# A change to a kernel

A Trainium2 kernel in Tile for eight cores. Each change is traced through the code before it is run; then its result is given, and at the end why.

## The inputs

The reference program's inputs, by name, type and shape, before any split over the cores:

~~~text
L0_attn_x: bfloat16 [2, 512, 512]
L0_attn_in_proj_w: bfloat16 [18560, 512]
L0_attn_conv_w: bfloat16 [10240, 1, 4]
L0_attn_conv_b: bfloat16 [10240]
L0_attn_dt_bias: bfloat16 [128]
L0_attn_A_log: bfloat16 [128]
L0_attn_D: bfloat16 [128]
L0_attn_norm_w: bfloat16 [8192]
L0_attn_out_proj_w: bfloat16 [512, 8192]
L0_ffn_W: bfloat16 [512, 512]
L0_ffn_b: bfloat16 [512]
L0_ffn_A: bfloat16 [16, 16, 512]
L0_ffn_B: bfloat16 [16, 512, 16]
L0_ffn_probs: bfloat16 [16]
~~~

## The kernel

This version passes the check below.

~~~python
import numpy as np
import ml_dtypes
from concourse import mybir, bass
import concourse.tile as tile
F = mybir.ActivationFunctionType
A = mybir.AluOpType
BF = mybir.dt.bfloat16
F32 = mybir.dt.float32
SH = ("core_a", "core_b", "hbm")
EPS = 1e-5
def input_shard_spec():
    return {
        "L0_attn_dt_bias": (SH,),
        "L0_attn_A_log": (SH,),
        "L0_attn_D": (SH,),
        "L0_attn_norm_w": (SH,),
        "L0_attn_out_proj_w": (None, SH),
    }
def _consts():
    i = np.arange(128)
    ident = (i[:, None] == i[None, :])
    t1 = (i[:, None] <= i[None, :])
    t2 = (i[:, None] > i[None, :])
    ones = np.ones((128, 128))
    m = np.arange(32)
    s0 = (m[None, :] == (i % 16)[:, None])
    s1 = ((m[None, :] - 16) == (i % 16)[:, None])
    c = np.concatenate([ident, t1, t2, ones, s0, s1], axis=1).astype(np.float32)
    h = np.arange(16)
    nd = -((i[:, None] % 16) == h[None, :]).astype(np.float32) * (i[:, None] < 48)
    nd = np.repeat(nd[:, :, None], 128, axis=2).reshape(128, 2048)
    mk = np.tile(np.where(i[:, None] > i[None, :], -1e37, 0.0), (1, 4))
    c = np.concatenate([c, mk.astype(np.float32)], axis=1)
    return c.astype(ml_dtypes.bfloat16), nd.astype(ml_dtypes.bfloat16)
def kernel(tc, ins, outs):
    nc = tc.nc
    V, S, G, T, SY = nc.vector, nc.scalar, nc.gpsimd, nc.tensor, nc.sync
    out = outs[0]
    x = ins["L0_attn_x"]
    W = ins["L0_attn_in_proj_w"]
    cwd = ins["L0_attn_conv_w"]
    cbd = ins["L0_attn_conv_b"]
    pid = SY.partition_id()
    cst_np, nd_np = _consts()
    cst_d = nc.inline_tensor(cst_np, name="cst_tab")
    nd_d = nc.inline_tensor(nd_np, name="nd_tab")
    GRP = [list(range(8))]
    with tc.sbuf_pool(name="sb", bufs=1) as sb, \
            tc.sbuf_pool(name="wk", bufs=2) as wk, \
            tc.psum_pool(name="ps", bufs=1) as ps:
        recv = [sb.tile([128, 1024], BF, name=f"recv{z}") for z in range(4)]
        every_t = sb.tile([128, 8, 512], BF, name="every")
        every = [every_t[z * 32:(z + 1) * 32] for z in range(4)]
        cc_cm = tc.collective(replica_groups=GRP, shared_outs=[r[:] for r in recv] + [every_t[:]], sems=8)
        cc = cc_cm.__enter__()
        def pmm(dt=F32, shape=(128, 512), tag="mm", bufs=3):
            return ps.tile(list(shape), dt, name="p_" + tag, tag=tag, bufs=bufs)
        cst = sb.tile([128, 1088], BF, name="cst")
        SY.dma_start(out=cst[:], in_=cst_d[:, :])
        ident, t1, t2, ones = (cst[:, k * 128:(k + 1) * 128] for k in range(4))
        mask4 = cst[:, 576:1088]
        sel = [cst[:, 512:544], cst[:, 544:576]]
        def stage():
            return wk.tile([128, 4, 512], BF, name="stg", tag="stg", bufs=4)
        xts = [stage(), stage()]
        for hf in range(2):
            for b in range(2):
                q = hf * 4 + b * 2
                S.dma_start(out=xts[hf][:, b * 2:b * 2 + 2, :], in_=x[b, hf * 256:(hf + 1) * 256, :].rearrange("(a p) d -> p a d", p=128))
        wsts = {}
        w0 = stage()
        SY.dma_start(out=w0[0:16, 2, :], in_=W[bass.ds(pid * 16 + 18432, 16), :])
        SY.dma_start(out=w0[:, 0:1, :], in_=W[bass.ds(pid * 128 + 16384, 128), :].rearrange("(a p) d -> p a d", p=128))
        SY.dma_start(out=w0[:, 1:2, :], in_=W[bass.ds(pid * 128 + 17408, 128), :].rearrange("(a p) d -> p a d", p=128))
        wsts.update({8: w0[:, 0], 9: w0[:, 1], 18: w0[:, 2]})
        for j, base in ((0, 8192), (10, 0)):
            for i in range(2):
                w = stage()
                SY.dma_start(out=w[:], in_=W[bass.ds(pid * 1024 + base + i * 512, 512), :].rearrange("(a p) d -> p a d", p=128))
                wsts.update({j + i * 4 + k: w[:, k] for k in range(4)})
        cw = sb.tile([128, 10, 4], BF, name="cw")
        SY.dma_start(out=cw[:, 0:8, :], in_=cwd[bass.ds(pid * 1024, 1024), :, :].rearrange("(a p) o k -> p a (o k)", p=128))
        SY.dma_start(out=cw[:, 8:9, :], in_=cwd[bass.ds(pid * 128 + 8192, 128), :, :].rearrange("(a p) o k -> p a (o k)", p=128))
        SY.dma_start(out=cw[:, 9:10, :], in_=cwd[bass.ds(pid * 128 + 9216, 128), :, :].rearrange("(a p) o k -> p a (o k)", p=128))
        cb = sb.tile([1, 1280], BF, name="cb")
        SY.dma_start(out=cb[0:1, 0:1024], in_=cbd[bass.ds(pid * 1024, 1024)].unsqueeze(0))
        SY.dma_start(out=cb[0:1, 1024:1152], in_=cbd[bass.ds(pid * 128 + 8192, 128)].unsqueeze(0))
        SY.dma_start(out=cb[0:1, 1152:1280], in_=cbd[bass.ds(pid * 128 + 9216, 128)].unsqueeze(0))
        small = sb.tile([128, 3, 16], BF, name="small")
        S.dma_start(out=small[:, 0, :], in_=ins["L0_attn_dt_bias"][:].partition_broadcast(128))
        S.dma_start(out=small[:, 1, :], in_=ins["L0_attn_A_log"][:].partition_broadcast(128))
        S.dma_start(out=small[:, 2, :], in_=ins["L0_attn_D"][:].partition_broadcast(128))
        drhs = [sb.tile([128, 2048], BF, name=f"drhs{i}") for i in range(2)]
        for i in range(2):
            S.dma_start(out=drhs[i][:], in_=nd_d[:, :])
        osts = []
        for i in range(2):
            o = stage()
            S.dma_start(out=o[:].rearrange("p (a x) c -> p a (x c)", a=2), in_=ins["L0_attn_out_proj_w"][i * 256:(i + 1) * 256, :].rearrange("(a p) c -> p a c", p=128))
            osts.append(o[:].rearrange("p (a x) c -> p a (x c)", a=2))
        nw8 = sb.tile([8, 128], BF, name="nw8")
        S.dma_start(out=nw8[:], in_=ins["L0_attn_norm_w"][:].rearrange("(a p) -> a p", p=128))
        fw = stage()
        S.dma_start(out=fw[:], in_=ins["L0_ffn_W"][:, :].rearrange("(a p) d -> p a d", p=128))
        fA = sb.tile([128, 2, 512], BF, name="fA")
        S.dma_start(out=fA[:], in_=ins["L0_ffn_A"][:, :, :].rearrange("e r d -> (e r) d").rearrange("(a p) d -> p a d", p=128))
        fB = sb.tile([128, 4, 16, 16], BF, name="fB")
        for a in range(4):
            S.dma_start(out=fB[:, a, :, :], in_=ins["L0_ffn_B"][:, a * 128:(a + 1) * 128, :].rearrange("e p r -> p e r"))
        fbias = sb.tile([1, 512], BF, name="fbias")
        S.dma_start(out=fbias[:], in_=ins["L0_ffn_b"][:].unsqueeze(0))
        probs = sb.tile([128, 16], BF, name="probs")
        S.dma_start(out=probs[:], in_=ins["L0_ffn_probs"][:].partition_broadcast(128))
        xr = sb.tile([32, 4, 512], BF, name="xr")
        for b in range(2):
            SY.dma_start(out=xr[b * 16:(b + 1) * 16, :, :], in_=x[b, :, :].rearrange("(z q p) d -> q p z d", q=8, p=16)[bass.ds(pid, 1), :, :, :].rearrange("q p z d -> (q p) z d"))
        mhalf = sb.tile([128, 1], F32, name="mhalf")
        V.memset(mhalf[:], -0.5)
        WT = sb.tile([128, 4, 2320], BF, name="WT")
        xnT = sb.tile([128, 4, 1024], BF, name="xnT")
        def w_transpose(tiles, width):
            n = len(tiles)
            p = pmm(BF, (128, 4, n * 128), "tp", 1)
            for j, e in enumerate(tiles):
                for kt in range(4):
                    T.transpose(p[:, kt, j * 128:j * 128 + width], wsts[e][0:width, kt * 128:(kt + 1) * 128], ident[0:width, 0:width])
            c0 = tiles[0] * 128
            V.tensor_copy(WT[:, :, c0:c0 + (n - 1) * 128 + width], p[:, :, 0:(n - 1) * 128 + width])
        def layernorm(dst, src, n):
            st = wk.tile([128, 6], F32, name="st")
            V.bn_stats(st[0:n, :], src)
            mv = wk.tile([128, 2], F32, name="mv")
            V.bn_aggr(mv[0:n, :], st[0:n, :])
            rs = wk.tile([128, 1], F32, name="rs")
            G.tensor_scalar(rs[0:n, :], mv[0:n, 1:2], EPS, None, op0=A.add)
            G.tensor_tensor(rs[0:n, :], rs[0:n, :], mhalf[0:n, :], op=A.pow)
            V.tensor_scalar(dst, src, mv[0:n, 0:1], rs[0:n, 0:1], op0=A.subtract, op1=A.mult)
        for qq in range(4):
            p = pmm(BF, (128, 4, 256), "tp", 1)
            for j in range(2):
                q = qq * 2 + j
                xn = wk.tile([128, 512], BF, name="xn")
                layernorm(xn[:], xts[q // 4][:, q % 4, :], 128)
                for kt in range(4):
                    T.transpose(p[:, kt, j * 128:(j + 1) * 128], xn[:, kt * 128:(kt + 1) * 128], ident)
            S.copy(xnT[:, :, qq * 256:(qq + 1) * 256], p[:])
        w_transpose([18], 16)
        pdt = pmm(F32, (128, 8, 16), "mm")
        for q in range(8):
            for kt in range(4):
                T.matmul(pdt[:, q, :], lhsT=xnT[:, kt, q * 128:(q + 1) * 128], rhs=WT[:, kt, 2304:2320], start=(kt == 0), stop=(kt == 3))
        dt = sb.tile([128, 8, 16], F32, name="dt")
        V.tensor_tensor(dt[:], pdt[:], small[:, 0:1, :].to_broadcast([128, 8, 16]), op=A.add)
        S.activation(dt[:], dt[:], F.Softplus)
        V.tensor_scalar(dt[:], dt[:], 0.0, 100.0, op0=A.max, op1=A.min)
        dtb = sb.tile([128, 8, 16], BF, name="dtb")
        V.tensor_copy(dtb[:], dt[:])
        negA = sb.tile([128, 16], F32, name="negA")
        S.activation(negA[:], small[:, 1, :], F.Exp)
        av = sb.tile([128, 8, 16], F32, name="av")
        V.scalar_tensor_tensor(av[:], dt[:], -1.0, negA[:].unsqueeze(1).to_broadcast([128, 8, 16]), op0=A.mult, op1=A.mult)
        def split3(dst3, src):
            V.tensor_copy(dst3[0], src)
            r = wk.tile([128, 8, 16], F32, name="r3", bufs=1)
            V.tensor_tensor(r[:], src, dst3[0], op=A.subtract)
            V.tensor_copy(dst3[1], r[:])
            r2 = wk.tile([128, 8, 16], F32, name="r4", bufs=1)
            V.tensor_tensor(r2[:], r[:], dst3[1], op=A.subtract)
            V.tensor_copy(dst3[2], r2[:])
        a3 = sb.tile([128, 3, 8, 16], BF, name="a3")
        split3([a3[:, i] for i in range(3)], av[:])
        pcum = pmm(F32, (128, 3, 128), "mm")
        for j, m in enumerate((t1, t2, ones)):
            for i in range(3):
                T.matmul(pcum[:, j, :], lhsT=m, rhs=a3[:, i].rearrange("p a b -> p (a b)"), start=(i == 0), stop=(i == 2))
        eAS = sb.tile([128, 3, 8, 16], F32, name="eAS")
        S.activation(eAS[:].rearrange("p c a b -> p c (a b)"), pcum[:], F.Exp)
        eASb = sb.tile([128, 3, 8, 16], BF, name="eASb")
        V.tensor_copy(eASb[:], eAS[:])
        acum = sb.tile([128, 8, 16], F32, name="acum")
        V.tensor_copy(acum[:].rearrange("p a b -> p (a b)"), pcum[:, 0, :])
        vt = wk.tile([128, 8, 16], F32, name="vt", bufs=1)
        V.scalar_tensor_tensor(vt[:], acum[:], 4.0, acum[:], op0=A.mult, op1=A.add)
        vd = wk.tile([128, 8, 16], F32, name="vd", bufs=1)
        V.tensor_tensor(vd[:], vt[:], acum[:], op=A.subtract)
        V.tensor_tensor(acum[:], vt[:], vd[:], op=A.subtract)
        pc = sb.tile([128, 8, 128], BF, name="pc")
        V.memset(pc[:], 0.0)
        V.memset(pc[:, :, 48:51], 1.0)
        split3([pc[:, :, i * 16:(i + 1) * 16] for i in range(3)], acum[:])
        dl = sb.tile([128, 8, 128], BF, name="dl")
        p = pmm(BF, (128, 8, 128), "tp", 1)
        for q in range(8):
            T.transpose(p[:, q, :], pc[:, q, :], ident)
        V.tensor_copy(dl[:], p[:])
        def drows(q):
            for i in range(3):
                SY.dma_start(out=drhs[q % 2][48 + i:49 + i, :], in_=dl[i * 16:(i + 1) * 16, q, :])
        for e in range(0, 18, 2):
            w_transpose([e, e + 1], 128)
        diag = sb.tile([128, 10, 4, 128], BF, name="diag")
        cwf = sb.tile([128, 10, 4], F32, name="cwf")
        V.tensor_copy(cwf[:], cw[:])
        for ct in range(10):
            for k in range(4):
                V.tensor_scalar(diag[:, ct, k, :], ident, cwf[:, ct, k:k + 1], None, op0=A.mult)
        DI = sb.tile([128, 16, 128], BF, name="DI")
        Df = sb.tile([128, 16], F32, name="Df")
        V.tensor_copy(Df[:], small[:, 2, :])
        for h in range(16):
            V.tensor_scalar(DI[:, h, :], ident, Df[:, h:h + 1], None, op0=A.mult)
        pn = pmm(BF, (128, 8), "tp", 1)
        T.transpose(pn[:], nw8[:], ident[0:8, 0:8])
        nw = sb.tile([128, 8], F32, name="nw")
        V.tensor_copy(nw[:], pn[:])
        oT = sb.tile([128, 8, 512], BF, name="oT")
        for ct in range(8):
            p = pmm(BF, (128, 512), "tp", 1)
            for a in range(4):
                T.transpose(p[:, a * 128:(a + 1) * 128], osts[a // 2][:, a % 2, ct * 128:(ct + 1) * 128], ident)
            V.tensor_scalar(oT[:, ct, :], p[:], nw[:, ct:ct + 1], None, op0=A.mult)
        BT = sb.tile([128, 2, 512], BF, name="BT")
        fBs = fB
        for a in range(4):
            V.tensor_tensor(fBs[:, a], fB[:, a], probs[:].unsqueeze(2).to_broadcast([128, 16, 16]), op=A.mult)
        for kk in range(2):
            p = pmm(BF, (128, 512), "tp", 1)
            for a in range(4):
                T.transpose(p[:, a * 128:(a + 1) * 128], fBs[:, a, kk * 8:(kk + 1) * 8, :].rearrange("p e r -> p (e r)"), ident)
            V.tensor_copy(BT[:, kk, :], p[:])
        wef = sb.tile([128, 4, 512], BF, name="wef")
        for d in range(4):
            p = pmm()
            for kk in range(2):
                T.matmul(p[:], lhsT=fA[:, kk, d * 128:(d + 1) * 128], rhs=BT[:, kk, :], start=(kk == 0), stop=False)
            for a in range(4):
                T.matmul(p[:, a * 128:(a + 1) * 128], lhsT=fw[:, a, d * 128:(d + 1) * 128], rhs=ident, start=False, stop=(a == 3))
            S.copy(wef[:, d, :], p[:])
        raw = sb.tile([128, 10, 2, 516], BF, name="raw")
        for ct in range(10):
            G.memset(raw[:, ct, :, 0:3], 0.0)
        hTs, sgs = {}, {}
        St = [sb.tile([128, 1024], BF, name=f"St{b}") for b in range(2)]
        def in_proj(hf, cts):
            for ct in cts:
                p = pmm()
                for kt in range(4):
                    T.matmul(p[:], lhsT=WT[:, kt, ct * 128:(ct + 1) * 128], rhs=xnT[:, kt, hf * 512:(hf + 1) * 512], start=(kt == 0), stop=(kt == 3))
                S.copy(raw[:, ct, :, 3 + hf * 256:3 + hf * 256 + 256], p[:].rearrange("p (b t) -> p b t", b=2))
        def conv(q):
            hf, b, zz = q // 4, (q % 4) // 2, q % 2
            z = hf * 2 + zz
            hTs[q] = wk.tile([128, 1280], BF, name="hT", tag="hT", bufs=4)
            for c0, n in ((8, 2), (0, 4), (4, 4)):
                p = pmm()
                T.matmul(p[:, 0:n * 128], lhsT=ones[0:1, :], rhs=cb[0:1, c0 * 128:(c0 + n) * 128], start=True, stop=False)
                for j in range(n):
                    for k in range(4):
                        T.matmul(p[:, j * 128:(j + 1) * 128], lhsT=raw[:, c0 + j, b, z * 128 + k:z * 128 + k + 128], rhs=diag[:, c0 + j, k, :], start=False, stop=(j == n - 1 and k == 3))
                S.activation(hTs[q][:, c0 * 128:(c0 + n) * 128], p[:, 0:n * 128], F.Silu)
        def gate(q):
            sgs[q] = wk.tile([128, 1024], BF, name="sg", tag="sg", bufs=4)
            for j in range(2):
                p = pmm()
                for kt in range(4):
                    T.matmul(p[:], lhsT=xnT[:, kt, q * 128:(q + 1) * 128], rhs=WT[:, kt, 1280 + j * 512:1280 + (j + 1) * 512], start=(kt == 0), stop=(kt == 3))
                S.activation(sgs[q][:, j * 512:(j + 1) * 512], p[:], F.Silu)
        def ssd(q, part):
            hf, b, zz = q // 4, (q % 4) // 2, q % 2
            z = hf * 2 + zz
            drows(q)
            p = pmm(BF, (128, 256), "tp", 1)
            for j in range(2):
                T.transpose(p[:, j * 128:(j + 1) * 128], hTs[q][:, 1024 + j * 128:1152 + j * 128], ident)
            bcT = wk.tile([128, 256], BF, name="bcT")
            V.tensor_copy(bcT[:], p[:])
            pg = pmm(F32, (128, 128), "mm")
            T.matmul(pg[:], lhsT=bcT[:, 0:128], rhs=bcT[:, 128:256], start=True, stop=True)
            gs = wk.tile([128, 128], BF, name="gs")
            V.tensor_copy(gs[:], pg[:])
            xdt = wk.tile([128, 16, 64], BF, name="xdt")
            hv = hTs[q][:, 0:1024].rearrange("p (h d) -> p h d", d=64)
            G.tensor_tensor(xdt[:], hv, dtb[:, q, :].unsqueeze(2).to_broadcast([128, 16, 64]), op=A.mult)
            M = wk.tile([128, 16, 128], BF, name="M")
            for g4 in range(4):
                pd = pmm(F32, (128, 512), "df", 2)
                T.matmul(pd[:], lhsT=dl[:, q, :], rhs=drhs[q % 2][:, g4 * 512:(g4 + 1) * 512], start=True, stop=False)
                T.matmul(pd[:], lhsT=ident, rhs=mask4, start=False, stop=True)
                e = wk.tile([128, 4, 128], BF, name="e", bufs=2)
                S.activation(e[:].rearrange("p a b -> p (a b)"), pd[:], F.Exp)
                V.tensor_tensor(M[:, g4 * 4:(g4 + 1) * 4, :], e[:], gs[:].unsqueeze(1).to_broadcast([128, 4, 128]), op=A.mult)
            g = wk.tile([128, 1024], BF, name="g")
            for j in range(2):
                py = pmm(F32, (128, 512), "y", 2)
                if z > 0:
                    po = pmm()
                    T.matmul(po[:], lhsT=bcT[:, 128:256], rhs=St[b][:, j * 512:(j + 1) * 512], start=True, stop=True)
                    tmp = wk.tile([128, 8, 64], BF, name="tmp")
                    V.tensor_tensor(tmp[:], po[:].rearrange("p (h d) -> p h d", d=64), eAS[:, 0, q, j * 8:(j + 1) * 8].unsqueeze(2).to_broadcast([128, 8, 64]), op=A.mult)
                    T.matmul(py[:], lhsT=ident, rhs=tmp[:].rearrange("p a b -> p (a b)"), start=True, stop=False)
                for h8 in range(8):
                    h = j * 8 + h8
                    T.matmul(py[:, h8 * 64:(h8 + 1) * 64], lhsT=DI[:, h, :], rhs=hTs[q][:, h * 64:(h + 1) * 64], start=(z == 0 and h8 == 0), stop=False)
                for h8 in range(8):
                    h = j * 8 + h8
                    T.matmul(py[:, h8 * 64:(h8 + 1) * 64], lhsT=M[:, h, :], rhs=xdt[:, h, :], start=False, stop=(h8 == 7))
                V.tensor_tensor(g[:, j * 512:(j + 1) * 512], py[:], sgs[q][:, j * 512:(j + 1) * 512], op=A.mult)
            if z < 3:
                xd2 = wk.tile([128, 16, 64], BF, name="xd2")
                G.tensor_tensor(xd2[:], xdt[:], eASb[:, 1, q, :].unsqueeze(2).to_broadcast([128, 16, 64]), op=A.mult)
                if z > 0:
                    ss = wk.tile([128, 16, 64], BF, name="ss", bufs=1)
                    G.tensor_tensor(ss[:], St[b][:].rearrange("p (h d) -> p h d", d=64), eASb[:, 2, q, :].unsqueeze(2).to_broadcast([128, 16, 64]), op=A.mult)
                for j in range(2):
                    po = pmm()
                    T.matmul(po[:], lhsT=hTs[q][:, 1024:1152], rhs=xd2[:, j * 8:(j + 1) * 8, :].rearrange("p a b -> p (a b)"), start=True, stop=True)
                    if z > 0:
                        V.tensor_tensor(St[b][:, j * 512:(j + 1) * 512], po[:], ss[:, j * 8:(j + 1) * 8, :].rearrange("p a b -> p (a b)"), op=A.add)
                    else:
                        V.tensor_copy(St[b][:, j * 512:(j + 1) * 512], po[:])
            sq = wk.tile([128, 1024], BF, name="sq", bufs=1)
            ssq = wk.tile([128, 1], F32, name="ssq")
            S.activation(sq[:], g[:], F.Square, accum_out=ssq[:])
            rr = wk.tile([128, 1], F32, name="rr")
            V.tensor_scalar(rr[:], ssq[:], 1.0 / 1024, EPS, op0=A.mult, op1=A.add)
            G.tensor_tensor(rr[:], rr[:], mhalf[:], op=A.pow)
            p = pmm(BF, (128, 8, 128), "tp", 1)
            for ct in range(8):
                T.transpose(p[:, ct, :], g[:, ct * 128:(ct + 1) * 128], ident)
            gT = wk.tile([128, 8, 128], BF, name="gT", bufs=1)
            V.tensor_copy(gT[:], p[:])
            po = pmm()
            for ct in range(8):
                T.matmul(po[:], lhsT=gT[:, ct, :], rhs=oT[:, ct, :], start=(ct == 0), stop=(ct == 7))
            S.activation(part[:, b, :], po[:], F.Copy, scale=rr[:])
        def finish(z, part):
            inc = cc.remote_dma_broadcast_einops(recv[z][:], part[:].rearrange("p b f -> p (b f)"), remote_sem=cc.sems[2 * z], rearrange="R (S p) f -> S (R p) f")
            cc.wait_inc(cc.sems[2 * z], inc, acquire=[recv[z][:]])
            p1 = pmm(F32, (32, 512), "mm")
            for b in range(2):
                T.matmul(p1[:], lhsT=sel[b], rhs=recv[z][:, b * 512:(b + 1) * 512], start=(b == 0), stop=(b == 1))
            x1 = wk.tile([32, 512], F32, name="x1", bufs=1)
            V.tensor_tensor(x1[:], p1[:], xr[:, z, :], op=A.add)
            xn2 = wk.tile([32, 512], BF, name="xn2")
            layernorm(xn2[:], x1[:], 32)
            p = pmm(BF, (128, 4, 32), "tp", 1)
            for kt in range(4):
                T.transpose(p[:, kt, :], xn2[:, kt * 128:(kt + 1) * 128], ident[0:32, 0:32])
            xt2 = wk.tile([128, 4, 32], BF, name="xt2")
            V.tensor_copy(xt2[:], p[:])
            p2 = pmm(F32, (32, 512), "mm")
            T.matmul(p2[:], lhsT=ones[0:1, 0:32], rhs=fbias[:], start=True, stop=False)
            for kt in range(4):
                T.matmul(p2[:], lhsT=xt2[:, kt, :], rhs=wef[:, kt, :], start=False, stop=(kt == 3))
            ob = sb.tile([32, 512], BF, name=f"ob{z}")
            V.tensor_tensor(ob[:], p2[:], x1[:], op=A.add)
            inc = cc.remote_dma_broadcast_einops(every[z], ob[:], remote_sem=cc.sems[2 * z + 1], repeat="R p f -> S p R f")
            cc.wait_inc(cc.sems[2 * z + 1], inc, acquire=[every[z]])
            for b in range(2):
                SY.dma_start(out=out[b, z * 128:(z + 1) * 128, :].rearrange("(r p) d -> p r d", p=16), in_=every_t[z * 32 + b * 16:z * 32 + (b + 1) * 16, :, :])
        for hf in range(2):
            in_proj(hf, [8, 9] + list(range(8)))
            for q in range(hf * 4, hf * 4 + 4):
                conv(q)
                gate(q)
            for zz in range(2):
                part = wk.tile([128, 2, 512], BF, name="part")
                for b in range(2):
                    ssd(hf * 4 + b * 2 + zz, part)
                finish(hf * 2 + zz, part)
        cc_cm.__exit__(None, None, None)
~~~

## The check

Each version is built for the chip and then run in the instruction-level simulator with its race detector on. The run must end, and the outputs must be finite and agree with the reference within bounds. A version can fail by a data race, a semaphore race, a deadlock, NaN or inf, wrong values, a read of memory that it has not written, or a refusal by the build. The simulator fills memory that was never written with NaN and refuses most reads of bytes that still belong to an earlier tile. Tile gives a tile its slot at its first write; tiles of one tag take their slots in the order in which the code first writes them, while other ready work may be reordered; a deadlock over slots is found when the kernel is built.

## Change 1, to the kernel above

~~~diff
--- before.py
+++ after.py
@@ -6,6 +6,7 @@
 A = mybir.AluOpType
 BF = mybir.dt.bfloat16
 F32 = mybir.dt.float32
+F16 = mybir.dt.float16
 SH = ("core_a", "core_b", "hbm")
 EPS = 1e-5
 def input_shard_spec():
@@ -25,13 +26,9 @@
     m = np.arange(32)
     s0 = (m[None, :] == (i % 16)[:, None])
     s1 = ((m[None, :] - 16) == (i % 16)[:, None])
-    c = np.concatenate([ident, t1, t2, ones, s0, s1], axis=1).astype(np.float32)
-    h = np.arange(16)
-    nd = -((i[:, None] % 16) == h[None, :]).astype(np.float32) * (i[:, None] < 48)
-    nd = np.repeat(nd[:, :, None], 128, axis=2).reshape(128, 2048)
-    mk = np.tile(np.where(i[:, None] > i[None, :], -1e37, 0.0), (1, 4))
-    c = np.concatenate([c, mk.astype(np.float32)], axis=1)
-    return c.astype(ml_dtypes.bfloat16), nd.astype(ml_dtypes.bfloat16)
+    tap = (np.arange(63)[None, :] == (i % 63)[:, None]) & (i < 126)[:, None]
+    c = np.concatenate([ident, t1, t2, ones, s0, s1, tap], axis=1).astype(np.float32)
+    return c.astype(ml_dtypes.bfloat16)
 def kernel(tc, ins, outs):
     nc = tc.nc
     V, S, G, T, SY = nc.vector, nc.scalar, nc.gpsimd, nc.tensor, nc.sync
@@ -41,12 +38,11 @@
     cwd = ins["L0_attn_conv_w"]
     cbd = ins["L0_attn_conv_b"]
     pid = SY.partition_id()
-    cst_np, nd_np = _consts()
-    cst_d = nc.inline_tensor(cst_np, name="cst_tab")
-    nd_d = nc.inline_tensor(nd_np, name="nd_tab")
+    cst_d = nc.inline_tensor(_consts(), name="cst_tab")
     GRP = [list(range(8))]
     with tc.sbuf_pool(name="sb", bufs=1) as sb, \
             tc.sbuf_pool(name="wk", bufs=2) as wk, \
+            tc.tile_pool(name="dr", bufs=1, space=bass.MemoryType.DRAM) as dr, \
             tc.psum_pool(name="ps", bufs=1) as ps:
         recv = [sb.tile([128, 1024], BF, name=f"recv{z}") for z in range(4)]
         every_t = sb.tile([128, 8, 512], BF, name="every")
@@ -55,13 +51,13 @@
         cc = cc_cm.__enter__()
         def pmm(dt=F32, shape=(128, 512), tag="mm", bufs=3):
             return ps.tile(list(shape), dt, name="p_" + tag, tag=tag, bufs=bufs)
-        cst = sb.tile([128, 1088], BF, name="cst")
-        SY.dma_start(out=cst[:], in_=cst_d[:, :])
+        cst = sb.tile([128, 640], BF, name="cst")
+        S.dma_start(out=cst[:, 0:639], in_=cst_d[:, :])
         ident, t1, t2, ones = (cst[:, k * 128:(k + 1) * 128] for k in range(4))
-        mask4 = cst[:, 576:1088]
         sel = [cst[:, 512:544], cst[:, 544:576]]
+        tapm = cst[:, 576:639]
         def stage():
-            return wk.tile([128, 4, 512], BF, name="stg", tag="stg", bufs=4)
+            return wk.tile([128, 4, 512], BF, name="stg", tag="stg", bufs=7)
         xts = [stage(), stage()]
         for hf in range(2):
             for b in range(2):
@@ -78,21 +74,33 @@
                 w = stage()
                 SY.dma_start(out=w[:], in_=W[bass.ds(pid * 1024 + base + i * 512, 512), :].rearrange("(a p) d -> p a d", p=128))
                 wsts.update({j + i * 4 + k: w[:, k] for k in range(4)})
-        cw = sb.tile([128, 10, 4], BF, name="cw")
-        SY.dma_start(out=cw[:, 0:8, :], in_=cwd[bass.ds(pid * 1024, 1024), :, :].rearrange("(a p) o k -> p a (o k)", p=128))
-        SY.dma_start(out=cw[:, 8:9, :], in_=cwd[bass.ds(pid * 128 + 8192, 128), :, :].rearrange("(a p) o k -> p a (o k)", p=128))
-        SY.dma_start(out=cw[:, 9:10, :], in_=cwd[bass.ds(pid * 128 + 9216, 128), :, :].rearrange("(a p) o k -> p a (o k)", p=128))
-        cb = sb.tile([1, 1280], BF, name="cb")
-        SY.dma_start(out=cb[0:1, 0:1024], in_=cbd[bass.ds(pid * 1024, 1024)].unsqueeze(0))
-        SY.dma_start(out=cb[0:1, 1024:1152], in_=cbd[bass.ds(pid * 128 + 8192, 128)].unsqueeze(0))
-        SY.dma_start(out=cb[0:1, 1152:1280], in_=cbd[bass.ds(pid * 128 + 9216, 128)].unsqueeze(0))
+        cwf_d = dr.tile([1281, 4], BF, name="cwf_d")
+        SY.dma_start(out=cwf_d[0:1024, :], in_=cwd[bass.ds(pid * 1024, 1024), :, :].rearrange("c o k -> c (o k)"))
+        SY.dma_start(out=cwf_d[1024:1152, :], in_=cwd[bass.ds(pid * 128 + 8192, 128), :, :].rearrange("c o k -> c (o k)"))
+        SY.dma_start(out=cwf_d[1152:1280, :], in_=cwd[bass.ds(pid * 128 + 9216, 128), :, :].rearrange("c o k -> c (o k)"))
+        Wd = sb.tile([128, 2, 21, 63], BF, name="Wd")
+        cwr = sb.tile([128, 21, 4], BF, name="cwr")
+        G.memset(cwr[:], 0.0)
+        for sh in range(2):
+            SY.dma_start(out=cwr[sh * 63:sh * 63 + 63, 0:20, 0:3], in_=cwf_d[0:1260, sh:sh + 3].rearrange("(g c) k -> c g k", c=63))
+            SY.dma_start(out=cwr[sh * 63:sh * 63 + 20, 20, 0:3], in_=cwf_d[1260:1280, sh:sh + 3])
+        for pr in range(2):
+            V.tensor_tensor(Wd[:, pr], tapm.unsqueeze(1).to_broadcast([128, 21, 63]), cwr[:, :, 2 * pr:2 * pr + 1].to_broadcast([128, 21, 63]), op=A.mult)
+        wdf = Wd[126:127, 0].rearrange("p g c -> p (g c)")
+        SY.dma_start(out=wdf[:, 0:1024], in_=cbd[bass.ds(pid * 1024, 1024)].unsqueeze(0))
+        SY.dma_start(out=wdf[:, 1024:1152], in_=cbd[bass.ds(pid * 128 + 8192, 128)].unsqueeze(0))
+        SY.dma_start(out=wdf[:, 1152:1280], in_=cbd[bass.ds(pid * 128 + 9216, 128)].unsqueeze(0))
+        R2 = []
+        for b in range(2):
+            r = sb.tile([128, 21, 260], BF, name=f"R2{b}")
+            G.memset(r[:], 1.0)
+            G.memset(r[:, :, 0:3], 0.0)
+            SY.dma_start(out=r[126:127, :, 0:3], in_=cst_d[0:1, 384:447].rearrange("o (g c) -> o g c", c=3))
+            R2.append(r)
         small = sb.tile([128, 3, 16], BF, name="small")
         S.dma_start(out=small[:, 0, :], in_=ins["L0_attn_dt_bias"][:].partition_broadcast(128))
         S.dma_start(out=small[:, 1, :], in_=ins["L0_attn_A_log"][:].partition_broadcast(128))
         S.dma_start(out=small[:, 2, :], in_=ins["L0_attn_D"][:].partition_broadcast(128))
-        drhs = [sb.tile([128, 2048], BF, name=f"drhs{i}") for i in range(2)]
-        for i in range(2):
-            S.dma_start(out=drhs[i][:], in_=nd_d[:, :])
         osts = []
         for i in range(2):
             o = stage()
@@ -120,7 +128,7 @@
         xnT = sb.tile([128, 4, 1024], BF, name="xnT")
         def w_transpose(tiles, width):
             n = len(tiles)
-            p = pmm(BF, (128, 4, n * 128), "tp", 1)
+            p = pmm(BF, (128, 4, n * 128), "tp", 2)
             for j, e in enumerate(tiles):
                 for kt in range(4):
                     T.transpose(p[:, kt, j * 128:j * 128 + width], wsts[e][0:width, kt * 128:(kt + 1) * 128], ident[0:width, 0:width])
@@ -136,7 +144,7 @@
             G.tensor_tensor(rs[0:n, :], rs[0:n, :], mhalf[0:n, :], op=A.pow)
             V.tensor_scalar(dst, src, mv[0:n, 0:1], rs[0:n, 0:1], op0=A.subtract, op1=A.mult)
         for qq in range(4):
-            p = pmm(BF, (128, 4, 256), "tp", 1)
+            p = pmm(BF, (128, 4, 256), "tp", 2)
             for j in range(2):
                 q = qq * 2 + j
                 xn = wk.tile([128, 512], BF, name="xn")
@@ -159,105 +167,79 @@
         S.activation(negA[:], small[:, 1, :], F.Exp)
         av = sb.tile([128, 8, 16], F32, name="av")
         V.scalar_tensor_tensor(av[:], dt[:], -1.0, negA[:].unsqueeze(1).to_broadcast([128, 8, 16]), op0=A.mult, op1=A.mult)
-        def split3(dst3, src):
-            V.tensor_copy(dst3[0], src)
-            r = wk.tile([128, 8, 16], F32, name="r3", bufs=1)
-            V.tensor_tensor(r[:], src, dst3[0], op=A.subtract)
-            V.tensor_copy(dst3[1], r[:])
-            r2 = wk.tile([128, 8, 16], F32, name="r4", bufs=1)
-            V.tensor_tensor(r2[:], r[:], dst3[1], op=A.subtract)
-            V.tensor_copy(dst3[2], r2[:])
-        a3 = sb.tile([128, 3, 8, 16], BF, name="a3")
-        split3([a3[:, i] for i in range(3)], av[:])
+        a16 = sb.tile([128, 8, 16], F16, name="a16")
+        V.tensor_scalar(a16[:], av[:], -110.0, None, op0=A.max)
         pcum = pmm(F32, (128, 3, 128), "mm")
         for j, m in enumerate((t1, t2, ones)):
-            for i in range(3):
-                T.matmul(pcum[:, j, :], lhsT=m, rhs=a3[:, i].rearrange("p a b -> p (a b)"), start=(i == 0), stop=(i == 2))
+            T.matmul(pcum[:, j, :], lhsT=m, rhs=a16[:].rearrange("p a b -> p (a b)"), start=True, stop=True)
         eAS = sb.tile([128, 3, 8, 16], F32, name="eAS")
         S.activation(eAS[:].rearrange("p c a b -> p c (a b)"), pcum[:], F.Exp)
         eASb = sb.tile([128, 3, 8, 16], BF, name="eASb")
         V.tensor_copy(eASb[:], eAS[:])
-        acum = sb.tile([128, 8, 16], F32, name="acum")
-        V.tensor_copy(acum[:].rearrange("p a b -> p (a b)"), pcum[:, 0, :])
-        vt = wk.tile([128, 8, 16], F32, name="vt", bufs=1)
-        V.scalar_tensor_tensor(vt[:], acum[:], 4.0, acum[:], op0=A.mult, op1=A.add)
-        vd = wk.tile([128, 8, 16], F32, name="vd", bufs=1)
-        V.tensor_tensor(vd[:], vt[:], acum[:], op=A.subtract)
-        V.tensor_tensor(acum[:], vt[:], vd[:], op=A.subtract)
-        pc = sb.tile([128, 8, 128], BF, name="pc")
-        V.memset(pc[:], 0.0)
-        V.memset(pc[:, :, 48:51], 1.0)
-        split3([pc[:, :, i * 16:(i + 1) * 16] for i in range(3)], acum[:])
-        dl = sb.tile([128, 8, 128], BF, name="dl")
-        p = pmm(BF, (128, 8, 128), "tp", 1)
-        for q in range(8):
-            T.transpose(p[:, q, :], pc[:, q, :], ident)
-        V.tensor_copy(dl[:], p[:])
-        def drows(q):
-            for i in range(3):
-                SY.dma_start(out=drhs[q % 2][48 + i:49 + i, :], in_=dl[i * 16:(i + 1) * 16, q, :])
-        for e in range(0, 18, 2):
-            w_transpose([e, e + 1], 128)
-        diag = sb.tile([128, 10, 4, 128], BF, name="diag")
-        cwf = sb.tile([128, 10, 4], F32, name="cwf")
-        V.tensor_copy(cwf[:], cw[:])
-        for ct in range(10):
-            for k in range(4):
-                V.tensor_scalar(diag[:, ct, k, :], ident, cwf[:, ct, k:k + 1], None, op0=A.mult)
+        raw_d = dr.tile([1280, 2, 512], BF, name="raw_d")
+        hTs, sgs, bcTs, gss, xdts, xd2s, Ms, gs_, rrs = ({} for _ in range(9))
         DI = sb.tile([128, 16, 128], BF, name="DI")
         Df = sb.tile([128, 16], F32, name="Df")
         V.tensor_copy(Df[:], small[:, 2, :])
         for h in range(16):
             V.tensor_scalar(DI[:, h, :], ident, Df[:, h:h + 1], None, op0=A.mult)
-        pn = pmm(BF, (128, 8), "tp", 1)
-        T.transpose(pn[:], nw8[:], ident[0:8, 0:8])
         nw = sb.tile([128, 8], F32, name="nw")
-        V.tensor_copy(nw[:], pn[:])
         oT = sb.tile([128, 8, 512], BF, name="oT")
-        for ct in range(8):
-            p = pmm(BF, (128, 512), "tp", 1)
+        wef = sb.tile([128, 4, 512], BF, name="wef")
+        def prep_out():
+            pn = pmm(BF, (128, 8), "tp", 2)
+            T.transpose(pn[:], nw8[:], ident[0:8, 0:8])
+            V.tensor_copy(nw[:], pn[:])
+            for ct in range(8):
+                p = pmm(BF, (128, 512), "tp", 2)
+                for a in range(4):
+                    T.transpose(p[:, a * 128:(a + 1) * 128], osts[a // 2][:, a % 2, ct * 128:(ct + 1) * 128], ident)
+                V.tensor_scalar(oT[:, ct, :], p[:], nw[:, ct:ct + 1], None, op0=A.mult)
+        def prep_ffn():
+            BT = sb.tile([128, 2, 512], BF, name="BT")
+            fBs = fB
             for a in range(4):
-                T.transpose(p[:, a * 128:(a + 1) * 128], osts[a // 2][:, a % 2, ct * 128:(ct + 1) * 128], ident)
-            V.tensor_scalar(oT[:, ct, :], p[:], nw[:, ct:ct + 1], None, op0=A.mult)
-        BT = sb.tile([128, 2, 512], BF, name="BT")
-        fBs = fB
-        for a in range(4):
-            V.tensor_tensor(fBs[:, a], fB[:, a], probs[:].unsqueeze(2).to_broadcast([128, 16, 16]), op=A.mult)
-        for kk in range(2):
-            p = pmm(BF, (128, 512), "tp", 1)
-            for a in range(4):
-                T.transpose(p[:, a * 128:(a + 1) * 128], fBs[:, a, kk * 8:(kk + 1) * 8, :].rearrange("p e r -> p (e r)"), ident)
-            V.tensor_copy(BT[:, kk, :], p[:])
-        wef = sb.tile([128, 4, 512], BF, name="wef")
-        for d in range(4):
-            p = pmm()
+                V.tensor_tensor(fBs[:, a], fB[:, a], probs[:].unsqueeze(2).to_broadcast([128, 16, 16]), op=A.mult)
             for kk in range(2):
-                T.matmul(p[:], lhsT=fA[:, kk, d * 128:(d + 1) * 128], rhs=BT[:, kk, :], start=(kk == 0), stop=False)
-            for a in range(4):
-                T.matmul(p[:, a * 128:(a + 1) * 128], lhsT=fw[:, a, d * 128:(d + 1) * 128], rhs=ident, start=False, stop=(a == 3))
-            S.copy(wef[:, d, :], p[:])
-        raw = sb.tile([128, 10, 2, 516], BF, name="raw")
-        for ct in range(10):
-            G.memset(raw[:, ct, :, 0:3], 0.0)
-        hTs, sgs = {}, {}
+                p = pmm(BF, (128, 512), "tp", 2)
+                for a in range(4):
+                    T.transpose(p[:, a * 128:(a + 1) * 128], fBs[:, a, kk * 8:(kk + 1) * 8, :].rearrange("p e r -> p (e r)"), ident)
+                V.tensor_copy(BT[:, kk, :], p[:])
+            for d in range(4):
+                p = pmm()
+                for kk in range(2):
+                    T.matmul(p[:], lhsT=fA[:, kk, d * 128:(d + 1) * 128], rhs=BT[:, kk, :], start=(kk == 0), stop=False)
+                for a in range(4):
+                    T.matmul(p[:, a * 128:(a + 1) * 128], lhsT=fw[:, a, d * 128:(d + 1) * 128], rhs=ident, start=False, stop=(a == 3))
+                S.copy(wef[:, d, :], p[:])
         St = [sb.tile([128, 1024], BF, name=f"St{b}") for b in range(2)]
         def in_proj(hf, cts):
             for ct in cts:
                 p = pmm()
                 for kt in range(4):
                     T.matmul(p[:], lhsT=WT[:, kt, ct * 128:(ct + 1) * 128], rhs=xnT[:, kt, hf * 512:(hf + 1) * 512], start=(kt == 0), stop=(kt == 3))
-                S.copy(raw[:, ct, :, 3 + hf * 256:3 + hf * 256 + 256], p[:].rearrange("p (b t) -> p b t", b=2))
+                rw = wk.tile([128, 512], BF, name="rw", bufs=4)
+                S.copy(rw[:], p[:])
+                SY.dma_start(out=raw_d[ct * 128:(ct + 1) * 128, :, hf * 256:(hf + 1) * 256], in_=rw[:].rearrange("p (b t) -> p b t", b=2))
+        def load_taps(hf):
+            for b in range(2):
+                for sh in range(2):
+                    c0 = 3 - sh if hf == 0 else 0
+                    t0 = 0 if hf == 0 else 253 + sh
+                    n = 258 - c0
+                    SY.dma_start(out=R2[b][sh * 63:sh * 63 + 63, 0:20, c0:258], in_=raw_d[0:1260, b, t0:t0 + n].rearrange("(g c) t -> c g t", c=63))
+                    SY.dma_start(out=R2[b][sh * 63:sh * 63 + 20, 20, c0:258], in_=raw_d[1260:1280, b, t0:t0 + n])
         def conv(q):
             hf, b, zz = q // 4, (q % 4) // 2, q % 2
             z = hf * 2 + zz
             hTs[q] = wk.tile([128, 1280], BF, name="hT", tag="hT", bufs=4)
-            for c0, n in ((8, 2), (0, 4), (4, 4)):
-                p = pmm()
-                T.matmul(p[:, 0:n * 128], lhsT=ones[0:1, :], rhs=cb[0:1, c0 * 128:(c0 + n) * 128], start=True, stop=False)
+            for g0, n in ((16, 5), (0, 8), (8, 8)):
+                p = pmm(F32, (128, 512), "mm")
                 for j in range(n):
-                    for k in range(4):
-                        T.matmul(p[:, j * 128:(j + 1) * 128], lhsT=raw[:, c0 + j, b, z * 128 + k:z * 128 + k + 128], rhs=diag[:, c0 + j, k, :], start=False, stop=(j == n - 1 and k == 3))
-                S.activation(hTs[q][:, c0 * 128:(c0 + n) * 128], p[:, 0:n * 128], F.Silu)
+                    for pr in range(2):
+                        T.matmul(p[:, j * 63:(j + 1) * 63], lhsT=R2[b][0:127, g0 + j, zz * 128 + 2 * pr:zz * 128 + 2 * pr + 128], rhs=Wd[0:127, pr, g0 + j, :], start=(pr == 0 and j == 0), stop=(j == n - 1 and pr == 1))
+                w = min(1280, (g0 + n) * 63) - g0 * 63
+                S.activation(hTs[q][:, g0 * 63:g0 * 63 + w], p[:, 0:w], F.Silu)
         def gate(q):
             sgs[q] = wk.tile([128, 1024], BF, name="sg", tag="sg", bufs=4)
             for j in range(2):
@@ -265,31 +247,41 @@
                 for kt in range(4):
                     T.matmul(p[:], lhsT=xnT[:, kt, q * 128:(q + 1) * 128], rhs=WT[:, kt, 1280 + j * 512:1280 + (j + 1) * 512], start=(kt == 0), stop=(kt == 3))
                 S.activation(sgs[q][:, j * 512:(j + 1) * 512], p[:], F.Silu)
-        def ssd(q, part):
-            hf, b, zz = q // 4, (q % 4) // 2, q % 2
-            z = hf * 2 + zz
-            drows(q)
-            p = pmm(BF, (128, 256), "tp", 1)
+        def qz(q):
+            return q // 4, (q % 4) // 2, (q // 4) * 2 + q % 2
+        def bcast_rhs(q):
+            ar = wk.tile([128, 16, 128], F16, name="ar", tag="stg", bufs=7)
+            G.affine_select(out=ar[:], in_=a16[:, q, :].unsqueeze(2).to_broadcast([128, 16, 128]), pattern=[[0, 16], [1, 128]], compare_op=A.is_ge, fill=0.0, base=0, channel_multiplier=-1)
+            return ar
+        def ssd_pre(q):
+            hf, b, z = qz(q)
+            ar = bcast_rhs(q)
+            p = pmm(BF, (128, 256), "tp", 2)
             for j in range(2):
                 T.transpose(p[:, j * 128:(j + 1) * 128], hTs[q][:, 1024 + j * 128:1152 + j * 128], ident)
-            bcT = wk.tile([128, 256], BF, name="bcT")
+            bcTs[q] = bcT = wk.tile([128, 256], BF, name="bcT")
             V.tensor_copy(bcT[:], p[:])
             pg = pmm(F32, (128, 128), "mm")
             T.matmul(pg[:], lhsT=bcT[:, 0:128], rhs=bcT[:, 128:256], start=True, stop=True)
             gs = wk.tile([128, 128], BF, name="gs")
-            V.tensor_copy(gs[:], pg[:])
-            xdt = wk.tile([128, 16, 64], BF, name="xdt")
+            V.tensor_tensor(gs[:], pg[:], t1, op=A.mult)
+            xdts[q] = xdt = wk.tile([128, 16, 64], BF, name="xdt", bufs=3)
             hv = hTs[q][:, 0:1024].rearrange("p (h d) -> p h d", d=64)
             G.tensor_tensor(xdt[:], hv, dtb[:, q, :].unsqueeze(2).to_broadcast([128, 16, 64]), op=A.mult)
-            M = wk.tile([128, 16, 128], BF, name="M")
+            Ms[q] = M = wk.tile([128, 16, 128], BF, name="M", tag="stg", bufs=7)
             for g4 in range(4):
-                pd = pmm(F32, (128, 512), "df", 2)
-                T.matmul(pd[:], lhsT=dl[:, q, :], rhs=drhs[q % 2][:, g4 * 512:(g4 + 1) * 512], start=True, stop=False)
-                T.matmul(pd[:], lhsT=ident, rhs=mask4, start=False, stop=True)
+                pd = pmm(F32, (128, 512), "df", 1)
+                T.matmul(pd[:], lhsT=t2, rhs=ar[:, g4 * 4:(g4 + 1) * 4, :].rearrange("p a b -> p (a b)"), start=True, stop=True)
                 e = wk.tile([128, 4, 128], BF, name="e", bufs=2)
                 S.activation(e[:].rearrange("p a b -> p (a b)"), pd[:], F.Exp)
                 V.tensor_tensor(M[:, g4 * 4:(g4 + 1) * 4, :], e[:], gs[:].unsqueeze(1).to_broadcast([128, 4, 128]), op=A.mult)
-            g = wk.tile([128, 1024], BF, name="g")
+            if z < 3:
+                xd2s[q] = xd2 = wk.tile([128, 16, 64], BF, name="xd2")
+                G.tensor_tensor(xd2[:], xdt[:], eASb[:, 1, q, :].unsqueeze(2).to_broadcast([128, 16, 64]), op=A.mult)
+        def ssd_y(q):
+            hf, b, z = qz(q)
+            bcT, M, xdt = bcTs[q], Ms[q], xdts[q]
+            gs_[q] = g = wk.tile([128, 1024], BF, name="g")
             for j in range(2):
                 py = pmm(F32, (128, 512), "y", 2)
                 if z > 0:
@@ -297,17 +289,17 @@
                     T.matmul(po[:], lhsT=bcT[:, 128:256], rhs=St[b][:, j * 512:(j + 1) * 512], start=True, stop=True)
                     tmp = wk.tile([128, 8, 64], BF, name="tmp")
                     V.tensor_tensor(tmp[:], po[:].rearrange("p (h d) -> p h d", d=64), eAS[:, 0, q, j * 8:(j + 1) * 8].unsqueeze(2).to_broadcast([128, 8, 64]), op=A.mult)
-                    T.matmul(py[:], lhsT=ident, rhs=tmp[:].rearrange("p a b -> p (a b)"), start=True, stop=False)
                 for h8 in range(8):
                     h = j * 8 + h8
-                    T.matmul(py[:, h8 * 64:(h8 + 1) * 64], lhsT=DI[:, h, :], rhs=hTs[q][:, h * 64:(h + 1) * 64], start=(z == 0 and h8 == 0), stop=False)
+                    T.matmul(py[:, h8 * 64:(h8 + 1) * 64], lhsT=DI[:, h, :], rhs=hTs[q][:, h * 64:(h + 1) * 64], start=(h8 == 0), stop=False)
                 for h8 in range(8):
                     h = j * 8 + h8
-                    T.matmul(py[:, h8 * 64:(h8 + 1) * 64], lhsT=M[:, h, :], rhs=xdt[:, h, :], start=False, stop=(h8 == 7))
+                    T.matmul(py[:, h8 * 64:(h8 + 1) * 64], lhsT=M[:, h, :], rhs=xdt[:, h, :], start=False, stop=(h8 == 7 and z == 0))
+                if z > 0:
+                    T.matmul(py[:], lhsT=ident, rhs=tmp[:].rearrange("p a b -> p (a b)"), start=False, stop=True)
                 V.tensor_tensor(g[:, j * 512:(j + 1) * 512], py[:], sgs[q][:, j * 512:(j + 1) * 512], op=A.mult)
             if z < 3:
-                xd2 = wk.tile([128, 16, 64], BF, name="xd2")
-                G.tensor_tensor(xd2[:], xdt[:], eASb[:, 1, q, :].unsqueeze(2).to_broadcast([128, 16, 64]), op=A.mult)
+                xd2 = xd2s[q]
                 if z > 0:
                     ss = wk.tile([128, 16, 64], BF, name="ss", bufs=1)
                     G.tensor_tensor(ss[:], St[b][:].rearrange("p (h d) -> p h d", d=64), eASb[:, 2, q, :].unsqueeze(2).to_broadcast([128, 16, 64]), op=A.mult)
@@ -321,18 +313,21 @@
             sq = wk.tile([128, 1024], BF, name="sq", bufs=1)
             ssq = wk.tile([128, 1], F32, name="ssq")
             S.activation(sq[:], g[:], F.Square, accum_out=ssq[:])
-            rr = wk.tile([128, 1], F32, name="rr")
+            rrs[q] = rr = wk.tile([128, 1], F32, name="rr")
             V.tensor_scalar(rr[:], ssq[:], 1.0 / 1024, EPS, op0=A.mult, op1=A.add)
             G.tensor_tensor(rr[:], rr[:], mhalf[:], op=A.pow)
-            p = pmm(BF, (128, 8, 128), "tp", 1)
+        def ssd_out(q, part):
+            hf, b, z = qz(q)
+            g = gs_[q]
+            p = pmm(BF, (128, 8, 128), "tp", 2)
             for ct in range(8):
                 T.transpose(p[:, ct, :], g[:, ct * 128:(ct + 1) * 128], ident)
-            gT = wk.tile([128, 8, 128], BF, name="gT", bufs=1)
+            gT = wk.tile([128, 8, 128], BF, name="gT", bufs=2)
             V.tensor_copy(gT[:], p[:])
             po = pmm()
             for ct in range(8):
                 T.matmul(po[:], lhsT=gT[:, ct, :], rhs=oT[:, ct, :], start=(ct == 0), stop=(ct == 7))
-            S.activation(part[:, b, :], po[:], F.Copy, scale=rr[:])
+            S.activation(part[:, b, :], po[:], F.Copy, scale=rrs[q][:])
         def finish(z, part):
             inc = cc.remote_dma_broadcast_einops(recv[z][:], part[:].rearrange("p b f -> p (b f)"), remote_sem=cc.sems[2 * z], rearrange="R (S p) f -> S (R p) f")
             cc.wait_inc(cc.sems[2 * z], inc, acquire=[recv[z][:]])
@@ -343,7 +338,7 @@
             V.tensor_tensor(x1[:], p1[:], xr[:, z, :], op=A.add)
             xn2 = wk.tile([32, 512], BF, name="xn2")
             layernorm(xn2[:], x1[:], 32)
-            p = pmm(BF, (128, 4, 32), "tp", 1)
+            p = pmm(BF, (128, 4, 32), "tp", 2)
             for kt in range(4):
                 T.transpose(p[:, kt, :], xn2[:, kt * 128:(kt + 1) * 128], ident[0:32, 0:32])
             xt2 = wk.tile([128, 4, 32], BF, name="xt2")
@@ -358,14 +353,36 @@
             cc.wait_inc(cc.sems[2 * z + 1], inc, acquire=[every[z]])
             for b in range(2):
                 SY.dma_start(out=out[b, z * 128:(z + 1) * 128, :].rearrange("(r p) d -> p r d", p=16), in_=every_t[z * 32 + b * 16:z * 32 + (b + 1) * 16, :, :])
-        for hf in range(2):
-            in_proj(hf, [8, 9] + list(range(8)))
-            for q in range(hf * 4, hf * 4 + 4):
-                conv(q)
-                gate(q)
-            for zz in range(2):
-                part = wk.tile([128, 2, 512], BF, name="part")
-                for b in range(2):
-                    ssd(hf * 4 + b * 2 + zz, part)
-                finish(hf * 2 + zz, part)
+        order = [0, 2, 1, 3, 4, 6, 5, 7]
+        for e in (8, 0, 2, 4, 6):
+            w_transpose([e, e + 1], 128)
+            in_proj(0, [e, e + 1])
+        load_taps(0)
+        for e in range(10, 18, 2):
+            w_transpose([e, e + 1], 128)
+        for q in order[:4]:
+            gate(q)
+        prep_out()
+        parts = {}
+        for i, q in enumerate(order):
+            if i == 0:
+                for qq in order[:4]:
+                    conv(qq)
+                ssd_pre(q)
+                in_proj(1, [8, 9] + list(range(8)))
+                load_taps(1)
+                prep_ffn()
+            if i + 1 < 8:
+                n = order[i + 1]
+                if i + 1 >= 4:
+                    conv(n)
+                    gate(n)
+                ssd_pre(n)
+            ssd_y(q)
+            z = q // 4 * 2 + q % 2
+            if i % 2 == 0:
+                parts[z] = wk.tile([128, 2, 512], BF, name="part")
+            ssd_out(q, parts[z])
+            if i % 2 == 1:
+                finish(z, parts[z])
         cc_cm.__exit__(None, None, None)
~~~

### Trace

1. The diff, hunk by hunk.
   - `F16` is added. `_consts` drops `nd` and the mask and adds `tap`; the table is now 4·128+32+32+63 = 639 columns.
   - The pool `dr` (DRAM) is new. `cst` is [128,640] with 0:639 loaded on the S queue. `stg` goes from 4 to 7 slots.
   - `cw`, `cb`, `drhs` and `diag` give way to `cwf_d`, `cwr`, `Wd` and `R2`.
   - Tag "tp" has 2 banks, "df" has 1.
   - `split3`, `acum`, `pc`, `dl` and `drows` give way to `a16` (fp16) and `bcast_rhs`.
   - `raw` becomes DRAM `raw_d` through `rw` and `load_taps`.
   - `conv` uses groups of 63 channels.
   - `ssd` splits into `ssd_pre`, `ssd_y` and `ssd_out`, with the `tmp` matmul moved last.
   - The main loop is software-pipelined over `order`.

2. Constants. `tapm = cst[:, 576:639]` starts after 512+64 = 576 and ends at the last loaded column. Column 639 is never written; `sel`, `ident`, `t1`, `t2` and `ones` all end at or before 576, so nothing reads it.

3. Is every byte of `Wd` right and written? `cwr` is zeroed, then rows sh·63..sh·63+62, groups 0..19, get `cwf_d[0:1260, sh:sh+3]`, and 20 rows of group 20 get channels 1260..1279. `cwf_d` rows 0..1279 are filled by three DMAs (1024, 128, 128); row 1280 is unread. `Wd[p,pr,g,c] = tapm[p,c]*cwr[p,g,2*pr]`: for p = sh·63+c this is tap sh+2·pr, so the four pairs give taps 0, 2, 1, 3. Row 126 of `tapm` is zero by `(i < 126)`, so the multiply leaves zero there. The DMAs then put 1024+128+128 = 1280 biases in `Wd[126:127, 0]`, flat index 63g+c being the channel. `pr=1` stays 0, so bias enters once. The V write and the DMA writes overlap on one tile, and the dependence on that tile orders them.

4. `R2` contents. Row block sh at column j must hold time j+sh-3 relative to the half. Half 0: sh=0 has c0=3, n=255, times 0..254; sh=1 has c0=2, n=256, times 0..255. Columns before c0 are zero from `G.memset(r[:, :, 0:3], 0.0)`. Half 1: t0 = 253+sh, n=258, times 253..510 and 254..511, inside 512. Conv's highest column is 128+2+127 = 257, and 258 columns are loaded. Row 126 is 1.0 from the memset; its columns 0:3 come from `cst_d[0:1, 384:447]`, 63 values in the ones block, 21·3. Group 20 rows without a channel hold 0 or 1, finite, against zero weights. Matmul reads `0:127`, so row 127 is out. Every read byte has a writer.

5. `raw_d` ordering. `in_proj(0, …)` writes all ten channel tiles, times 0..255, before `load_taps(0)` reads 0..255. `in_proj(1)` writes 256..511 before `load_taps(1)`. The Trainium skill says two DMAs on one queue are not ordered by it, so a semaphore is needed; `raw_d` is a pool tile, whose accesses get dependences. `load_taps(1)` overwrites `R2` after the four convs of half 0 issued at i=0; that WAR also runs through a tile.

6. Conv in PSUM. n=8 covers 504 columns, n=5 covers 315; both fit 512. `start=(pr == 0 and j == 0)`: does j=1 add to stale data? The Trainium skill's PSUM page says the first flag clears the bits of the whole bank over the written quadrants, and M=128 covers all four. So j≥1 with pr=0 overwrites and pr=1 adds. Widths w: 1280-1008 = 272, 504, 504; `hTs` columns 1008..1280, 0..504, 504..1008 tile it exactly.

7. Decay. `ar[k,h,t] = a[k]` where t-k ≥ 0, else 0. With `t2[k,s] = k>s`, `pd[s,h,t]` sums a over s<k≤t, which is acum[t]-acum[s]. For t<s the sum is 0, exp is 1, and `gs = pg*t1` zeroes it since `t1[s,t] = s<=t`. No inf arises, as all a ≤ 0 and the clamp keeps them at -110 or above. fp16 keeps 11 bits; errors near magnitude 10 are about 0.004 where exp is already tiny. The clamp at -110 only moves values whose exp is negligible. fp16 moving with bf16 stationary: both are 2-byte inputs; the Trainium skill does not say that they must match, which leaves some doubt.

8. `py` order. DI starts at h8=0, each later h8 finds clear bits and overwrites, M adds, and `tmp` adds at the end with `stop=True`. At z=0 `stop` falls on the last M. Sums are unchanged.

9. PSUM banks: mm 3 + tp 2 + df 1 + y 2 = 8, each tile at most 2048 bytes ((128,8,128) bf16 is 2048).

10. `stg` tiles in first-write order: xts; w0; W tiles; osts (after layernorm); fw (after tiles 18, 8, 9 are transposed); ar(0); M(0); ar(2); M(2); ar(1); M(1); ar(3). Could ar(3) wait on a later reader? `fw` is last read in `prep_ffn` at i=0, and ar(3) comes at i=2. osts are last read in `prep_out`, before i=0. Tiles 10..17 are transposed before i=0. `fw`'s DMA on the S queue waits for transposes whose "tp" banks `S.copy` frees; the scheduler may place those copies ahead, since they do not depend on that DMA. No cycle appears. ar and M are 4096 bytes each, like the stage tile.

11. Other tags in the pipeline. hT has 4: conv(4) at i=3 takes hT of q=0, last read in `ssd_y(0)`. sg likewise. bcT 2: pre(1) at i=1 follows `ssd_y(0)`. xd2 2: the same. M(q) lives at most two at a time. g and rr 2: `ssd_out` follows in the same trip. part: z = 0,0,1,1,2,2,3,3. St[b] is written at z=0 by trips 0 and 1 and read by trips 2 and 3.

12. Space: sb is about 112,000 bytes (WT 18560, R2 21840, Wd 5292, the 8 KiB tiles and others), wk about 90,000 (stg 28672, hT 10240, sg 8192). The total is near 202,000, against about 212,992; over 10 KiB remains, so padding does not fill it.

13. Engine legality. `affine_select` on G reads and writes SBUF only. `gs` has one PSUM input on V. DMAs to partitions 63 and 126 are DMAs, not engine operands; `Wd` compute starts at partition 0. Collective calls are untouched; `prep_ffn` writes `wef` before the first `finish` at i=1.

14. Weighing. The riskiest new access is conv's read of `R2[b][0:127]`, closed by the two memsets, the `126:127` DMA and the t0/c0 arithmetic of `load_taps`. The residual doubts are the mixed fp16/bf16 matmul and the DRAM tile. The forecast is that the version passes.

Verdict before the run: it passes the check (chance of passing: 80 in 100).

### Result

The version passed the check.

## Why change 1 passed

A near version read memory that it had not written, or went out of bounds:

~~~text
concourse.bass_interp.WorkerFailure: Worker process crashed during simulation: 1 (exit code 1), 2 (exit code 1), 3 (exit code 1), 4 (exit code 1), 5 (exit code 1), 6 (exit code 1), 7 (exit code 1), 8 (exit code 1)
Worker 1 raised RuntimeError: Attempt to read data for sbuf tensor wef_382 (id: 79) accessed memory that's uninitialized
(The other workers' errors are in this exception's `raised`, and on stderr.)
~~~

From that version to this one:

~~~diff
--- before.py
+++ after.py
@@ -367,15 +367,14 @@
         for i, q in enumerate(order):
             if i == 0:
-                conv(q)
+                for qq in order[:4]:
+                    conv(qq)
                 ssd_pre(q)
-            if i == 1:
                 in_proj(1, [8, 9] + list(range(8)))
                 load_taps(1)
-            if i == 3:
                 prep_ffn()
             if i + 1 < 8:
                 n = order[i + 1]
-                conv(n)
                 if i + 1 >= 4:
+                    conv(n)
                     gate(n)
                 ssd_pre(n)
~~~

`finish` reads `wef` in `rhs=wef[:, kt, :]`. It first runs at i=1, since `if i % 2 == 1:` holds there. The kernel before the change filled `wef` ahead of the main loop; here `prep_ffn()` sits inside it, under `if i == 0:`, so all four `S.copy(wef[:, d, :], p[:])` are written before that read.

In the near version the call stood under `if i == 3:`. `finish(0)` at i=1 then came first in the code, with no earlier writer for a dependence, and the run stopped with "sbuf tensor wef_382 (id: 79) accessed memory that's uninitialized". The deciding rule is the check's: memory never written may as a rule not be read. The code fixes the order.

The same hunk closes a second place. `load_taps(1)` overwrites `R2` with half 1. In the near version it came at i=1, ahead of conv(1) at i=1 and conv(3) at i=2, which belong to half 0; those would have read the wrong times. The message shows only the `wef` read, so wrong values from this are not run. Here `for qq in order[:4]:` issues all four half-0 convs before `load_taps(1)`, and the tile's dependences keep the overwrite behind their reads.

On a chip. No chip run of this version is shown, and a pass in the simulator leaves that open.

The trace in hindsight. The forecast was right. Step 13 decided the `wef` place, "`prep_ffn` writes `wef` before the first `finish` at i=1", and step 5 the `R2` place, overwritten after the four convs of i=0. 

Step 5 took the DRAM tile's dependences from pool behaviour, step 7 left fp16 against bf16 operands open, and step 10 assumed that the scheduler can place the `S.copy` calls ahead. The pass settles all three for this build and simulator only.

To carry over. When a preparation block moves into a pipelined loop, find the first trip that reads its output and the last trip that reads what it overwrites, and check that the new trip lies between them.
